# A change to a kernel

A Trainium2 kernel in raw Bass. Each change is traced through the code before it is run; then its result is given, and at the end why.

## The inputs

The reference program's inputs, by name, type and shape:

~~~text
x: float32 [32, 128, 144]
cond_1152: float32 [32, 144]
L0_cond_W_qkv: float32 [144, 432]
L0_cond_b_qkv: float32 [432]
L0_cond_W_proj: float32 [144, 144]
L0_cond_b_proj: float32 [144]
L0_cond_W_fc1: float32 [144, 576]
L0_cond_b_fc1: float32 [576]
L0_cond_W_fc2: float32 [576, 144]
L0_cond_b_fc2: float32 [144]
L0_cond_W_ada: float32 [144, 864]
L0_cond_b_ada: float32 [864]
L1_cond_w_adaln: float32 [144, 864]
L1_cond_b_adaln: float32 [864]
L1_cond_w_qkv: float32 [144, 432]
L1_cond_b_qkv: float32 [432]
L1_cond_w_proj: float32 [144, 144]
L1_cond_b_proj: float32 [144]
L1_cond_w_gate: float32 [144, 4]
L1_cond_w1: float32 [4, 144, 576]
L1_cond_b1: float32 [4, 576]
L1_cond_w2: float32 [4, 576, 144]
L1_cond_b2: float32 [4, 144]
L2_cond_ln1_w: float32 [144]
L2_cond_ln1_b: float32 [144]
L2_cond_wq: float32 [144, 144]
L2_cond_wk: float32 [144, 144]
L2_cond_wv: float32 [144, 144]
L2_cond_wo: float32 [144, 144]
L2_cond_wo_b: float32 [144]
L2_cond_ln2_w: float32 [144]
L2_cond_ln2_b: float32 [144]
L2_cond_fc1_w: float32 [144, 576]
L2_cond_fc1_b: float32 [576]
L2_cond_fc2_w: float32 [576, 144]
L2_cond_fc2_b: float32 [144]
L2_cond_ada_w: float32 [144, 864]
L2_cond_ada_b: float32 [864]
L3_cond_P: float32 [144, 64]
L3_cond_W: float32 [2016, 144]
L3_cond_b: float32 [2016]
~~~

## The kernel

This version passes the check below. Parts that the changes do not touch are left out, as marked.

~~~python
import numpy as np
import concourse.bass as bass
from concourse import mybir
from contextlib import ExitStack
F32 = mybir.dt.float32
F32R = mybir.dt.float32r
ALU = mybir.AluOpType
ACT = mybir.ActivationFunctionType
AX = mybir.AxisListType
NB, T, C = 32, 128, 144
NH, HD = 16, 9
LAYERS = 3
C0 = 128
C1 = C - C0 + 1
S3 = 3 * C1
XW = C0 + S3
G, HG, HP = 4, 4, 32
WQKV = 2 * G * 128 + C
WC = 3 * C
FF = 4 * C
NE = 4
EXPERTS = (1, NE, 1)
FTILES = ((5,), (5, 4, 5, 4), (5,))
FTOT = tuple(sum(f) for f in FTILES)
WM = (FF, NE * FF + NE, FF)
WMX = max(WM)
# ... lines 27 to 29 left out
MT = 4
NM = NB // MT
NP = NB // 2
NL = NP + MT // 2
RD = 64
# ... lines 35 to 38 left out
K_ID, K_MQ, K_MK, K_MH, K_MW, K_IOTA, K_EYE, K_SGN, K_LOW = 0, 128, 129, 130, 131, 132, 133, 197, 261
K_N = K_LOW + NE * NE
FWD, BWD = 15, 6
RADD = bass.bass_isa.ReduceOp.add
def wait(eng, sem, value):
    if isinstance(value, int) and value <= 0:
        return
    eng.wait_ge(sem, value)
def cut(start, size):
    return slice(start, start + size) if isinstance(start, int) else bass.ds(start, size)
def program(nc, d, out, gates_dram, skew_dram):
    ctx = ExitStack()
    with ctx:
        def sb(name, shape, dt=F32):
            return ctx.enter_context(nc.sbuf_tensor(name, shape, dt))
        def sem(name):
            return ctx.enter_context(nc.semaphore(name))
        X = sb("X", [128, NB * C])
        K = sb("K", [128, K_N])
        ident = K[:, K_ID:K_ID + 128]
# ... lines 59 to 68 left out
        Ahi, Alo = sb("Ahi", [C0, WC], F32R), sb("Alo", [C0, WC], F32R)
        AW3 = sb("AW3", [128, WC], F32R)
        Mhi, Mlo = sb("Mhi", [C0, WMX], F32R), sb("Mlo", [C0, WMX], F32R)
        MW3 = sb("MW3", [128, WMX], F32R)
        wp0, wp1 = sb("wp0", [C0, 2, C]), sb("wp1", [128, 2, C])
        A4 = sb("A4", [128, NHALF * RD])[:, :]
# ... lines 75 to 91 stand in the diff
        BIG = sb("BIG", [128, 10240 + 2 * WMX])
        VAf = sb("VA", [128, 4 * NH * HP + 32])
        VA = VAf[:, 0:4 * NH * HP].rearrange("p (b h w) -> p b h w", b=4, h=NH)
        def V_heads(slot):
            half = 8 * HP + HD + 1
            return VAf[:, slot * NH * HP:slot * NH * HP + 2 * half].rearrange("p (j n) -> p j n", j=2)[:, :, 0:8 * HP]\
                .rearrange("p j (h w) -> p j h w", w=HP)[:, :, :, 0:HD]
# ... lines 99 to 101 left out
        oT = BIG[:, 5410:5922].rearrange("p (b n) -> p b n", b=2)
# ... lines 103 to 124 left out
        qprod, qtau, qdiag = sb("qprod", [128, 2, C]), sb("qtau", [128, RD]), sb("qdiag", [128, RD])
        qs, qc = sb("qscalars", [128, 8]), sb("qexponents", [128, 2])
# ... lines 127 to 133 stand in the diff
        SW1 += [BIG[0:C1, 4608:5120], crow[0:C1, :, :].rearrange("p l c -> p (l c)")[:, 0:512],
                gate[0:C1, :, :].rearrange("p b c -> p (b c)")[:, 0:512], b2[0:C1, :, :].rearrange("p e c -> p (e c)")[:, 0:512]]
# ... lines 136 to 143 left out
        PS = [PSA[:, 0:512], PSA[:, 512:1024], PSB[:, 0:512], PSB[:, 512:1024]]
# ... lines 145 to 154 left out
            sem("columns_turned"), sem("columns_ready"))
        s_cln = sem("columns_steps")
        s_st0, s_var, s_ln = sem("first_stats"), sem("variance_ready"), sem("rstd_steps")
# ... lines 158 to 165 stand in the diff
        pv_done, ot_ev = sem("pv_done"), sem("ot_copied")
        otr_done, rs_done, norm_done = sem("o_back"), sem("rsum_done"), sem("o_normalised")
        ot2_done, oT_ev = sem("o_transposed"), sem("oT_copied")
# ... lines 169 to 176 left out
        g_tp, g_row = sem("router_product"), sem("router_rows_ready")
        m_gate = [sem("mlp_gate_loaded0"), sem("mlp_gate_loaded1")]
        q_ld, q_step, qr_done = sem("p_loaded"), sem("qr_step"), sem("u_ready")
        q_ps, q_at, q_row = sem("p_transposed"), sem("p_rows_ready"), [sem("column_broadcast0"), sem("column_broadcast1")]
# ... lines 181 to 187 left out
        def load_rows(eng, dst, rows, s):
            eng.dma_start(dst[0:C1 - 1, :], rows[C0:C, :]).then_inc(s, 16)
            eng.dma_start(dst[C1 - 1:C1, :], rows[C:C + 1, :]).then_inc(s, 16)
# ... lines 191 to 199 left out
        def n_h(l, mlp):
            return l * (NP + NM + 1) + mlp * (NP + 1)
# ... lines 202 to 209 left out
        def qkv_bank(pn, s):
            return PS[3 if pn % NP == 0 and s else 4]
        def turn_bank(pn, j):
            return PS[5 if j == 3 else 4]
        def tail_bank(b):
            return PS[3 if b == NB - 2 else 7]
        def compact(t, rows):
            qk = t[0:rows, 0:2 * G * 128].rearrange("p (h w) -> p h w", w=HP)[:, :, 0:HD]
# ... lines 218 to 223 stand in the diff
            sp.dma_start(ctmp[:, 0, :], d["cond_t"][0:C0, :]).then_inc(ld_cond, 16)
            sp.dma_start(ctmp[0:C - C0, 1, :], d["cond_t"][C0:C, :]).then_inc(ld_cond, 16)
            sp.dma_start(K[:, :], d["consts"]).then_inc(ld_cond, 16)
# ... lines 227 to 237 left out
            def load_wp(l):
                for n in range(NH):
                    h, at = 8 * (n % 2) + 4 * (n // 4 % 2) + 2 * (n // 8) + n // 2 % 2, HD * n
                    rows = max(0, min(HD, C0 - at))
                    if rows:
                        sp.dma_start(wp0[at:at + rows, l % 2, :], d[f"wp{l}"][HD * h:HD * h + rows, :]).then_inc(ld_wp, 16)
                    if rows < HD:
                        at = max(at, C0) - C0
                        sp.dma_start(wp1[at:at + HD - rows, l % 2, :], d[f"wp{l}"][HD * h + rows:HD * h + HD, :]).then_inc(ld_wp, 16)
                sp.dma_start(wp1[C - C0:C1, l % 2, :], d[f"wp{l}"][C:C + 1, :]).then_inc(ld_wp, 16)
# ... lines 248 to 252 left out
            sp.dma_start(lnc[0:S3, 4:8], d["ln_col"][C0:XW, :]).then_inc(ld_ln, 16)
# ... lines 254 to 257 left out
            for l in range(LAYERS):
# ... lines 259 to 261 left out
                wait(sp, f2_done, n_unit(l) * MT)
                nt = EXPERTS[l] * FT
                sp.dma_start(w2[:, 0:nt, :], d[f"w2_{l}"].rearrange("(t p) c -> p t c", p=128)).then_inc(ld_w2, 16)
                if l == 1:
                    sp.dma_start(b2[:, :, :].rearrange("p e c -> p (e c)"),
                                 d["b2_1"].rearrange("o e c -> o (e c)").broadcast_to([128, NE * C])).then_inc(ld_w2, 16)
# ... lines 268 to 271 left out
                def load_mlp_gate(m, par):
                    wait(sp, res_done, n_batch(l, 1) + MT * (m - 1) if m > 1 else n_batch(l, 0))
                    for s in range(MT):
                        sp.dma_start(mgate[:, par, s * C:(s + 1) * C],
                                     gates_dram[cut(MT * m + s, 1), (2 * l + 1) * C:(2 * l + 2) * C]
                                     .broadcast_to([128, C])).then_inc(m_gate[par], 16)
# ... lines 278 to 288 left out
                if l == 1:
                    for s in range(2):
                        sp.dma_start(P0[s * RD:(s + 1) * RD, :].rearrange("i (n j) -> i n j", n=NHALF),
                                     skew_dram[s * NHALF:(s + 1) * NHALF, :].rearrange("n (i j) -> i n j", i=RD)).then_inc(sk_ld, 16)
# ... lines 293 to 313 left out
        def _(dve):
            V = nc.vector
            V.memset(sc1[:, :], 1.0).then_inc(s_silu, 1)
# ... lines 317 to 322 stand in the diff
            dve.wait_ge(s_silu, 2)
            V.reciprocal(ctmp[:, 2, :], ctmp[:, 2, :])
# ... lines 325 to 328 left out
            for q in range(4):
                last = V.memset(onec[q * NB:(q + 1) * NB, :], float(q % 2))
# ... lines 331 to 337 stand in the diff
                dve.wait_ge(va_set, 2)
                for j in range(2):
                    at = j * (HD + 1) + HD
# ... lines 341 to 345 left out
            def columns(l, ps):
                dve.wait_ge(s_ct, 1 if l == 0 else LAYERS)
                V.tensor_copy(col0[:, l, :, :], ps[:, 0:128].rearrange("p (k n) -> p k n", k=4))
                V.tensor_copy(col1[:, l, :, :], ps[0:S3, 128:256].rearrange("p (k n) -> p k n", k=4)).then_inc(s_cev, 1)
# ... lines 350 to 367 left out
            def qkv_split(l):
# ... lines 369 to 371 left out
                hi, lo, w3 = (t[:, 0:2 * C].rearrange("p (h w) -> p h w", w=HD) for t in (Ahi, Alo, AW3))
                V.tensor_tensor(lo, qk, hi.bitcast(F32), ALU.subtract)
                V.tensor_tensor(Alo[:, 2 * C:WC], v, Ahi[:, 2 * C:WC].bitcast(F32), ALU.subtract).then_inc(a_split, 1)
# ... lines 375 to 378 left out
            def mlp_split(l, q):
# ... lines 380 to 383 left out
                V.tensor_tensor(Mlo[:, at], wr[:, at], Mhi[:, at].bitcast(F32), ALU.subtract).then_inc(m_split, 1)
# ... lines 385 to 420 left out
            def normalise(b, slot):
                mu, rs = mean[:, cut(b, 1)], rstd[:, cut(b, 1)]
                V.tensor_scalar(xh[:, slot, 0:C0], xb(b, 0, C0), mu, rs, ALU.subtract, ALU.mult)
# ... lines 424 to 433 stand in the diff
                dve.wait_ge(y_read, ny + 1)
                V.tensor_tensor(xb(b), xb(b), ytmp[:, b % 2, :], ALU.add).then_inc(x_new, 1)
                dve.wait_ge(x_new, n + 1)
                dve.wait_ge(s_const, 1)
                V.bn_stats(st6[:, cut(b, 1), :], xb(b)).then_inc(res_done, 1)
# ... lines 439 to 452 stand in the diff
                                    PSA[:, :].rearrange("p (r g k) -> p r g k", r=2, g=G),
                                    AX.X, ALU.max, negate=True).then_inc(max_done, 1)
                def max_row(b, u):
                    dve.wait_ge(mt_done, NB * l + b + 1)
                    q = Q[:, u // 2, :, (u % 2) * 128:(u % 2) * 128 + 128]
                    V.tensor_tensor(q, q.bitcast(F32), PS[5][:, 0:128].rearrange("p (o n) -> p o n", o=1).broadcast_to([128, G, 128]),
# ... lines 459 to 462 left out
                def inverse_sums(b, u):
                    dve.wait_ge(otr_done, NB * l + b + 1)
                    V.reciprocal(rsum[:, u % 2, :].rearrange("p (s j) -> p s j", j=2), back_heads(b)[:, :, :, HD]).then_inc(rs_done, 1)
# ... lines 466 to 473 left out
                def pair(i, dev=None, stats=None, late=None):
                    def at(lag):
                        return 0 <= i - lag < NB // 2
                    def step(k):
# ... lines 478 to 544 left out
                def passage(rows, low, ones):
# ... lines 546 to 565 left out
                return pair, qk_low, h_second, passage
            def mlp(l, nxt):
                if nxt:
                    next_pair, next_low, next_second, next_passage = nxt
                def mlp_rows(m, par, part=range(MT)):
                    for s in part:
                        normalise(MT * m + s, MT * par + s)
# ... lines 573 to 579 stand in the diff
                        rt[:, 0:16], rt[:, 16:80], rt[:, 80:144], rt[:, 144:160], rt[:, 160:176], rt[:, 176:192],
                        rt[:, 192:208], rt[:, 208:224], rt[:, 224:228], rt[:, 228:232], rt[:, 232:236], rt[:, 236:240],
                        rt[:, 240:256])
                    def q4(a):
                        return a.rearrange("p (s e j) -> p s e j", s=MT, e=NE)
                    lj = lg.rearrange("p (s o j) -> p s o j", s=MT, o=1).broadcast_to([128, MT, NE, NE])
                    le = lg.rearrange("p (s e o) -> p s e o", s=MT, o=1).broadcast_to([128, MT, NE, NE])
                    low = K[:, K_LOW:K_N].rearrange("p (o e j) -> p o e j", o=1, e=NE).broadcast_to([128, MT, NE, NE])
                    if not first:
                        dve.wait_ge(g_th, m + 1)
                        dve.wait_ge(g_steps, n0 + 10)
# ... lines 591 to 593 left out
                        dve.wait_ge(g_steps, n0 + 11)
                        V.tensor_tensor(cw, t0, t1, ALU.add).then_inc(g_steps, 1)
                        dve.wait_ge(g_steps, n0 + 12)
# ... lines 597 to 599 left out
                    dve.wait_ge(g_steps, n0 + 1)
                    V.tensor_tensor(q4(gt), lj, le, ALU.is_gt)
                    V.tensor_tensor(q4(eq), lj, le, ALU.is_equal).then_inc(g_steps, 1)
                    dve.wait_ge(g_steps, n0 + 2)
                    V.tensor_tensor(q4(eq), q4(eq), low, ALU.mult).then_inc(g_steps, 1)
                    dve.wait_ge(g_steps, n0 + 3)
                    V.tensor_tensor(gt, gt, eq, ALU.add).then_inc(g_steps, 1)
                    dve.wait_ge(g_steps, n0 + 4)
                    V.tensor_reduce(rk, gt.rearrange("p (a j) -> p a j", j=NE), AX.X, ALU.add).then_inc(g_steps, 1)
                    dve.wait_ge(g_steps, n0 + 5)
                    V.tensor_scalar(r0, rk, 0.0, 0.5, ALU.is_equal, ALU.mult)
                    V.tensor_scalar(r1, rk, 1.0, 0.5, ALU.is_equal, ALU.mult).then_inc(g_steps, 1)
                    dve.wait_ge(g_steps, n0 + 6)
                    V.tensor_tensor(t0, r0, lg, ALU.mult)
                    V.tensor_tensor(t1, r1, lg, ALU.mult).then_inc(g_steps, 1)
                    dve.wait_ge(g_steps, n0 + 7)
                    V.tensor_reduce(m0, t0.rearrange("p (s e) -> p s e", s=MT), AX.X, ALU.add)
                    V.tensor_reduce(m1, t1.rearrange("p (s e) -> p s e", s=MT), AX.X, ALU.add).then_inc(g_steps, 1)
                    dve.wait_ge(g_steps, n0 + 8)
                    V.tensor_tensor(df, m0, m1, ALU.subtract).then_inc(g_steps, 1)
# ... lines 620 to 673 left out
                def expert_sums(m, e, batches, gate_par=None, gr=None):
# ... lines 675 to 677 left out
                    for s in batches:
                        n = (n_unit(l) + EXPERTS[l] * m + e) * MT + s
                        ps = PS[6 + s % 2][:, 0:C]
# ... lines 681 to 701 left out
                def mlp_out(m, par, gr, part=range(MT)):
                    last_n = (n_unit(l) + EXPERTS[l] * (m + 1)) * MT
                    n0 = n_batch(l, 1) + MT * m
# ... lines 705 to 825 left out
            attentions = [attention(l) for l in range(LAYERS)]
            for l in range(LAYERS):
                pair, passage = attentions[l][0], attentions[l][3]
                rows, low, step, mlp_out = mlp(l, attentions[l + 1] if l + 1 < LAYERS else None)
# ... lines 830 to 860 left out
        def _(act):
            S = nc.scalar
            act.wait_ge(ld_cond, 48)
            S.activation(ctmp[:, 2, :], ctmp[:, 0, :], ACT.Exp, scale=-1.0).then_inc(s_e, 1)
            S.activation(ctmp[0:C - C0, 3, :], ctmp[0:C - C0, 1, :], ACT.Exp, scale=-1.0).then_inc(s_e, 1)
# ... lines 866 to 870 left out
            def column_rows(l, ps):
                act.wait_ge(s_cps, l + 1)
                S.activation(crow[:, l, :], ps[:, 0:XW], ACT.Identity, bias=onec[:, 0:1]).then_inc(s_crow, 1)
            column_rows(0, PS[0])
            act.wait_ge(q_ps, 1)
            S.activation(QA[:, :], PS[6][:, 0:C], ACT.Copy).then_inc(q_at, 1)
# ... lines 877 to 881 left out
            def mlp_cast(l, q):
# ... lines 883 to 887 left out
                S.activation(Mhi[:, at], wr[:, at], ACT.Copy).then_inc(m_cast, 1)
                S.activation(MW3[0:S3, at], wr3[:, at], ACT.Copy).then_inc(m_cast, 1)
            def qkv_cast(l):
                wr, wr3 = raw(WQKV)
                act.wait_ge(ld_wq, 112 * (l + 1))
                wait(act, qkv_ps, NB * l)
                for t, (qk, v) in ((Ahi, compact(wr, C0)), (AW3[0:S3, :], compact(wr3, S3))):
                    S.activation(t[:, 0:2 * C].rearrange("p (h w) -> p h w", w=HD), qk, ACT.Copy)
                    S.activation(t[:, 2 * C:WC], v, ACT.Copy).then_inc(a_cast, 1)
            def setup_rest():
# ... lines 898 to 901 left out
                S.activation(gate_rows, PS[6][:, 0:GT], ACT.Copy).then_inc(s_gev, 1)
            def skew_copies():
                act.wait_ge(sk_ps, 2)
                for h in range(2):
                    S.activation(SV[:, h * 512:(h + 1) * 512], PS[2 + h][:, :], ACT.Copy).then_inc(sk_ev, 1)
# ... lines 907 to 919 stand in the diff
                    act.wait_ge(hf_ready, n_h(l, 0) + P + 1)
                    if P >= 2:
# ... lines 922 to 930 stand in the diff
                    wait(act, qk_turn, 4 * pn - 2 + 2 * s if pn else 0)
                    if n < 2:
# ... lines 933 to 946 stand in the diff
                    wait(act, s2_done, 4 * (pn - 2) + 2 * s + 2)
                    S.activation((Q, KK)[j % 2][:, pn % 2, :, s * 128:(s + 1) * 128],
                                 turn_bank(pn, j)[:, :].rearrange("p (g n) -> p g n", g=G), ACT.Copy).then_inc(qk_rd, 1)
                def exps(b, u, a):
                    act.wait_ge(s2_done, 2 * (NB * l + b) + 2 - a)
                    if b == 0:
                        wait(act, f2_done, n_unit(l) * MT)
                    if l == 1 and b == 0:
                        act.wait_ge(sk_st, 64)
                    wait(act, pv_done, NB * l + b - 1)
                    S.activation(PT[:, u % 2, a, :], PSB[:, :], ACT.Exp, scale=float(HD) ** -0.5).then_inc(exp_done, 1)
                def out_copy(b, u):
                    n = NB * l + b
                    act.wait_ge(pv_done, n + 1)
                    wait(act, otr_done, n - 1)
                    S.activation(OTs[:, u % 2, :], PS[6][:, 0:256], ACT.Copy).then_inc(ot_ev, 1)
                def oT_copy(b, u):
# ... lines 964 to 971 stand in the diff
                    e, o, pn = 2 * i, 2 * i + 1, NP * l + i
# ... lines 973 to 980 stand in the diff
                        oT_copy(e - 4, e % 2)
                    if last:
                        exps(o - 2, o % 2, 1)
                    if at(0):
                        qk_copy(pn, 2)
                    if at(1):
                        out_copy(e - 2, e % 2)
                    if at(0):
# ... lines 989 to 995 stand in the diff
                        oT_copy(o - 4, o % 2)
                    if at(-1):
                        qk_copy(pn + 1, 0)
# ... lines 999 to 1010 left out
                def passage(gelus, modulate, cast):
# ... lines 1012 to 1019 left out
                    gelus(0, 0, 0, range(1, 2))
                    modulate(1, range(2))
                    out_copy(b + 3, 1)
                    oT_copy(b + 2, 0)
                    gelus(0, 0, 0, range(2, 4))
# ... lines 1025 to 1038 stand in the diff
                gelu = ACT.Gelu if l == 2 else ACT.Gelu_apprx_tanh
                def mlp_modulate(m, part=range(MT)):
# ... lines 1041 to 1059 stand in the diff
                def gelus(m, par, e, part=None):
                    j0 = sum(FTILES[l][:e])
                    for j in range(j0, j0 + FTILES[l][e]) if part is None else part:
                        n = n_f1(l) + FTOT[l] * m + j
                        act.wait_ge(f1_done, n + 1)
                        if m:
                            wait(act, f2_done, (n_unit(l) + (4 * (m - 1) + 2 + e // 2 * 2 if l == 1 else m - 1)) * MT)
# ... lines 1067 to 1070 left out
                        S.activation(hm[0:rows, slot, :], PS[(par * FTOT[l] + j) % 2][0:rows, :], gelu).then_inc(gelu_done, 1)
                def mlp_step(m, par):
# ... lines 1073 to 1076 left out
                    act.wait_ge(g_tp, m + 1)
                    S.activation(logits, PS[2][0:NE, :], ACT.Copy).then_inc(g_row, 1)
# ... lines 1079 to 1081 left out
                    S.activation(rt[:, 236:240], rt[:, 232:236], ACT.Tanh).then_inc(g_th, 1)
# ... lines 1083 to 1093 left out
                def x_copy(q):
                    act.wait_ge(t_ps, q + 1)
                    wait(act, z_ps, q - 1)
                    at = (q % 2) * 512
                    S.activation(xT0[:, at:at + 512], PS[2][:, :], ACT.Copy)
                    S.activation(xT1[:, at:at + 512], PS[3][0:C - C0, :], ACT.Copy).then_inc(t_ev, 1)
# ... lines 1100 to 1139 left out
            attentions = [attention(l) for l in range(LAYERS)]
            qkv_cast(0)
            for l in range(LAYERS):
                pair = attentions[l][0]
                gelus, modulate, cast, step = mlp(l, attentions[l + 1] if l + 1 < LAYERS else None)
                if l == 0:
                    pair(-2)
                    pair(-1)
                for i in range(NP):
# ... lines 1149 to 1155 stand in the diff
        def _(pe):
            mm = nc.tensor.matmul
            def column_products(l, ps):
                for src, s, first in ((AC0, sc0, True), (AC1, sc1, False)):
                    for kind in range(4):
                        last = mm(ps[kind * NB:(kind + 1) * NB, 0:XW], s[:, :], src[l][:, kind * XW:(kind + 1) * XW],
                                  start=first, stop=not first)
                last.then_inc(s_cps, 1)
            def columns_turn(l, ps):
                pe.wait_ge(s_crow, l + 1)
                nc.tensor.transpose(ps[:, 0:128], crow[:, l, 0:C0], ident)
                nc.tensor.transpose(ps[0:S3, 128:256], crow[:, l, C0:XW], ident).then_inc(s_ct, 1)
# ... lines 1168 to 1185 left out
            column_products(0, PS[0])
            pe.wait_ge(q_ld, 64)
# ... lines 1188 to 1196 stand in the diff
                        a, b = b, a
                    last = mm(o, a, b, start=(k == 0), stop=(k == 3))
                return last
            def attention(l):
                def turn(P, par):
                    pe.wait_ge(xh_ready, n_batch(l, 0) + 2 * P + (4 if P == NL - 1 else 2))
                    if P < 2:
                        wait(pe, hf_ready, n_h(l, 0) + P)
                    else:
                        pe.wait_ge(mrow, NB * l + 2 * P - 3)
# ... lines 1207 to 1211 left out
                def qkv_product(P, s):
                    pn = NP * l + P
                    pe.wait_ge(h_ready, n_h(l, 0) + P + 1)
                    if P:
                        pe.wait_ge(qk_rd, 4 * pn - 1 + 3 * s)
                    else:
                        wait(pe, qk_rd, 4 * pn)
# ... lines 1219 to 1237 stand in the diff
                        wait(pe, max_done, 2 * (NB * l + b1) + a)
                    if b2 is not None:
                        pe.wait_ge(mrow, NB * l + b2 + 1)
                        wait(pe, exp_done, 2 * (NB * l + b2) + a)
                    for g in range(G):
                        for r in range(2):
                            if b1 is not None:
                                rows, q0, par = slice(HP * (2 * a + r), HP * (2 * a + r + 1)), (b1 % 2) * 128, b1 // 2 % 2
                                one = mm(PS[r][:, g * 128:(g + 1) * 128], Q[rows, par, g, q0:q0 + 128],
                                         KK[rows, par, g, q0:q0 + 128], start=True, stop=True)
                                if g == G - 1 and r == 1:
                                    one.then_inc(s1_done, 1)
# ... lines 1250 to 1256 left out
                def pv(b, u, a):
# ... lines 1258 to 1260 left out
                    if a == 1:
                        wait(pe, ot_ev, n)
                        pe.wait_ge(v_ev, n + 1)
# ... lines 1264 to 1271 left out
                def max_turn(b):
                    pe.wait_ge(max_done, 2 * (NB * l + b + 1))
                    if b % 2 == 0:
                        pe.wait_ge(qk_rd, 4 * (NP * l + b // 2 + 1))
                    else:
                        pe.wait_ge(hf_ready, n_h(l, 0) + b // 2 + 3)
                    nc.tensor.transpose(PS[5][:, 0:128], nmax, ident).then_inc(mt_done, 1)
# ... lines 1279 to 1296 left out
                def pair(i):
                    def at(lag):
                        return 0 <= i - lag < NB // 2
# ... lines 1300 to 1349 left out
                def passage(first, turn_rows):
# ... lines 1351 to 1360 left out
                    pe.wait_ge(h_ready, n_h(l, 0) + NL)
# ... lines 1362 to 1379 left out
            def mlp(l, nxt):
                if nxt:
                    next_pair, next_turn, next_product, next_qk, next_passage = nxt
                def turn_rows(m, par):
                    pe.wait_ge(xh_ready, n_batch(l, 1) + MT * (m + 1))
                    pe.wait_ge(hf_ready, n_h(l, 1) + m)
                    if m == 1:
                        pe.wait_ge(mrow, NB * (l + 1))
                        pe.wait_ge(qk_rd, 4 * NP * (l + 1))
                    for s in range(MT):
                        slot = MT * par + s
                        nc.tensor.transpose(PS[5][:, s * 128:(s + 1) * 128], xh[:, slot, 0:C0], ident)
                        last = nc.tensor.transpose(PS[4][0:S3, s * 128:(s + 1) * 128], xh[:, slot, C0:XW], ident)
                    last.then_inc(xt_done, 1)
                def first(m, par, e, part=None):
                    j0 = sum(FTILES[l][:e])
                    for j in range(j0, j0 + FTILES[l][e]) if part is None else (j0 + part,):
                        n = n_f1(l) + FTOT[l] * m + j
# ... lines 1398 to 1404 stand in the diff
                    k = at - (at > 4)
                    if not 0 < m < NM or at == 4 or k >= 4 + 2 * SQUARINGS:
# ... lines 1407 to 1415 left out
                    for half in range(2):
                        for n in range(NHALF // 2):
                            at = n * RD
                            for s in range(2):
                                rows, bank = slice(s * RD, (s + 1) * RD), (half + s) % 2
                                here = slice(bank * 512 + at, bank * 512 + at + RD)
                                last = mm(PS[2 + bank][rows, at:at + RD], a[rows, here], b[rows, here], start=True, stop=True)
                    last.then_inc(r_ps, 1)
# ... lines 1424 to 1430 stand in the diff
                        last = nc.tensor.transpose(PS[2][:, s * NE:(s + 1) * NE], logits[:, s * 128:(s + 1) * 128], ident[0:NE, 0:NE])
                    last.then_inc(g_ps, 1)
                def second(m, par, e, part=None):
                    t0 = (9 * e) // 2
                    pe.wait_ge(gelu_done, n_f1(l) + FTOT[l] * m + min(t0 + FT, FTOT[l]))
                    for s in range(MT) if part is None else (part,):
# ... lines 1437 to 1439 left out
                        wait(pe, acc_done, n - 1)
# ... lines 1441 to 1447 left out
                def mlp_step(m, par):
                    if m:
                        pe.wait_ge(h_ready, n_h(l, 1) + m + 1)
# ... lines 1451 to 1554 left out
            attentions = [attention(l) for l in range(LAYERS)]
            for l in range(LAYERS):
                pair = attentions[l][0]
                first, turn_rows, step = mlp(l, attentions[l + 1] if l + 1 < LAYERS else None)
# ... lines 1559 to 1565 left out
                for i in range(NP):
                    if i == 0:
                        pe.wait_ge(va_zero, 2)
                        pe.wait_ge(va_set, 1 if l < 2 else 3)
                        wait(pe, gelu_done, n_f1(l))
                    if i == 1:
                        pe.wait_ge(ld_wp, 288 * (l + 1))
                        wait(pe, acc_done, n_unit(l) * MT)
# ... lines 1574 to 1586 left out
        def _(pool):
            R = nc.gpsimd
            for k in range(2):
                pool.dma_start(QP[:, 0, k * RD:(k + 1) * RD], d["P"][0:C0, :]).then_inc(q_ld, 16)
                pool.dma_start(QP[0:C - C0, 1, k * RD:(k + 1) * RD], d["P"][C0:C, :]).then_inc(q_ld, 16)
            R.memset(UT[:, RD:C], 0.0)
            R.memset(qc[:, 0:1], 0.5)
            R.memset(qc[:, 1:2], -1.0).then_inc(q_step, 1)
# ... lines 1595 to 1605 stand in the diff
                at = j * (HD + 1) + HD
                last = R.memset(VA[:, :, 8 * j:8 * j + 8, at:at + 1], 1.0)
            last.then_inc(va_zero, 1)
            pool.wait_ge(q_step, 2)
            pool.wait_ge(q_at, 1)
# ... lines 1611 to 1710 left out
        for kind in (0, 1, 3, 4):
# ... lines 1712 to 1746 left out
        at = (e % 2) * 64
# ... lines 1748 to 1772 left out
~~~

## The check

Each version is built for the chip and then run in the instruction-level simulator with its race detector on. The run must end, and the outputs must be finite and agree with the reference within bounds. A version can fail by a data race, a semaphore race, a deadlock, NaN or inf, wrong values, a read of memory that it has not written, or a refusal by the build. The simulator fills memory that was never written with NaN and refuses most reads of bytes that still belong to an earlier tile. The race detector takes semaphore waits and drains, with what follows from them, as order. Queue order serves between TensorE's matmuls and transposes, except in the row-tile case below; on another engine it does not order a compute instruction's write after an earlier compute instruction's read, whatever the distance. It also counts as data races, when nothing orders them, two engines on one PSUM bank and 32-partition quadrant, reads included; two matmuls from different row tiles of one tiling mode into one bank and quadrant; and two Pool instructions in which different Q7 cores both read or both write the same 16 partitions, the cores being counted from each operand's start partition. A wait on an engine's compute instruction covers its earlier compute instructions. Most reads of SBUF or PSUM bytes last written under another tensor's name are refused, padding included.

## Change 1, to the kernel above

~~~diff
--- before.py
+++ after.py
@@ -75,17 +75,25 @@
         w2 = sb("w2", [128, NE * FT, C])
         b2 = sb("b2", [128, NE, C])
         xh = sb("xh", [128, 2 * MT, XW])
-        hf = sb("hf", [128, MT * 128])
-        hs = sb("hs", [S3, MT * 128])
-        hshi = sb("hshi", [S3, MT * 128], F32R)
-        hhi, hlo = sb("hhi", [128, 2, MT * 128], F32R), sb("hlo", [128, 2, MT * 128], F32R)
+        HB = MT * 128
+        hfs = sb("hfs", [128, 2 * HB])
+        hhs = sb("hhs", [128, 3 * HB], F32R)
+        hlo = sb("hlo", [128, 2, HB], F32R)
         h3 = sb("h3", [128, 2, MT * 128], F32R)
         Q = sb("Q", [128, 2, G, 256], F32R)
         KK = sb("KK", [128, 2, G, 256], F32R)
-        qtf = sb("qt", [128, 2 * 2 * NH * HP + HP], F32R)
-        qt = qtf[:, 0:2 * 2 * NH * HP].rearrange("p (s k h w) -> p s k h w", s=2, k=2, h=NH)
-        qt_dup = [qtf[:, at:at + 2 * 521].rearrange("p (k r) -> p k r", k=2)[:, :, 0:NH * HP]
-                  .rearrange("p k (h w) -> p k h w", h=NH)[:, :, :, 0:HD] for at in (HD, 2 * NH * HP + HD)]
+        QS = NH * HP
+        QK = QS + HP
+        qtf = sb("qt", [128, 2 * (QK + QS) + 2 * HP], F32R)
+        def qt_heads(s, q_at, k_at, width):
+            step, at = QK + k_at - q_at, s * (QK + QS) + q_at
+            return qtf[:, at:at + 2 * step].rearrange("p (k r) -> p k r", k=2)[:, :, 0:QS]\
+                .rearrange("p k (h w) -> p k h w", h=NH)[:, :, :, 0:width]
+        qt_high = [qt_heads(s, 0, HD, 2 * HD) for s in range(2)]
+        qt_low = [qt_heads(s, 2 * HD, 0, HD) for s in range(2)]
+        def qt_block(s, k, g):
+            at = s * (QK + QS) + k * QK + g * HG * HP
+            return qtf[:, at:at + HG * HP]
         gate = sb("gate", [128, 4, C])
         ytmp = sb("ytmp", [128, 2, C])
         mgate = sb("mgate", [128, 2, MT * C])
@@ -127,7 +135,7 @@
         qtree = [sb(f"qtree{n}", [128, 2, n]) for n in (72, 36, 18, 9, 4, 2, 1)]
         v_rows = skew_dram.rearrange("a b -> (a b)")[0:RD * C].rearrange("(k c) -> k c", c=C)
         QP = qprod[:, :, 0:2 * RD]
-        QU, qupd = sb("QU", [128, 2, RD]), sb("qupdate", [128, C])
+        QU, qupd = sb("QU", [128, 2, RD]), qtree[0][:, :, :].rearrange("p n c -> p (n c)")
         SKH = RD * RD // 2
         SW0 = (BIG[:, 2560:2560 + SKH], BIG[:, RAW0 + 2 * WQKV:RAW0 + 2 * WQKV + SKH])
         SW1 = [w2f[:, FT * C + n * 512:FT * C + (n + 1) * 512] for n in range(4)]
@@ -158,8 +166,8 @@
         xh_ready, xt_done = sem("xh_ready"), sem("xt_done")
         hf_ready, hhi_ready, h_ready = sem("hf_ready"), sem("hhi_ready"), sem("h_ready")
         qkv_ps, qk_hi, qk_lo, v_ev, va_set = (sem("qkv_product"), sem("qk_high"), sem("qk_low"), sem("v_ready"), sem("va_set"))
-        h3_set, va_zero = sem("h3_set"), sem("values_cleared")
-        qk_turn, qk_rd, qk_dup, qt_set = sem("qk_turned"), sem("qk_ready"), sem("qk_doubled"), sem("qt_set")
+        h3_set, va_zero, s_hfs = sem("h3_set"), sem("values_cleared"), sem("modulated_cleared")
+        qk_turn, qk_rd, qt_set = sem("qk_turned"), sem("qk_ready"), sem("qt_set")
         s1_done, max_done = sem("s1_done"), sem("max_done")
         mt_done, mrow = sem("max_transposed"), sem("max_row_written")
         s2_done, exp_done = sem("s2_done"), sem("exp_done")
@@ -218,6 +226,13 @@
             return qk, t[0:rows, 2 * G * 128:WQKV]
         def xb(b, lo=0, hi=C):
             return X[:, cut(b * C + lo, hi - lo)]
+        def pair_at(P):
+            if P >= NP:
+                n0 = 256 * (P - NP)
+                return (n0, HB + n0), (n0, HB + n0)
+            return ((0, 256), (256, HB)) if P % 2 == 0 else ((HB + 256, HB), (2 * HB, HB + 256))
+        def group_at(par):
+            return ((0, HB), (0, HB)) if par == 0 else ((HB, 0), (2 * HB, HB))
         block = ctx.enter_context(nc.Block())
         @block.sync
         def _(sp):
@@ -317,6 +332,7 @@
             V.memset(AW3[:, :].bitcast(F32), 0.0)
             V.memset(wp1[:, :, :], 0.0).then_inc(s_const, 1)
             V.memset(xh[:, :, :], 1.0)
+            V.memset(hfs[:, :], 0.0).then_inc(s_hfs, 1)
             dve.wait_ge(s_e, 2)
             V.tensor_scalar(ctmp[:, 2, :], ctmp[:, 2, :], 1.0, None, ALU.add)
             V.tensor_scalar(ctmp[0:C - C0, 3, :], ctmp[0:C - C0, 3, :], 1.0, None, ALU.add).then_inc(s_silu, 1)
@@ -331,7 +347,6 @@
             last.then_inc(s_const, 1)
             def constant_parts():
                 V.memset(nmax, 0.0)
-                V.memset(oT[:, :, :], 0.0)
                 V.memset(oq[:, :, C:C + 1], 1.0).then_inc(va_set, 1)
             def values_clear():
                 V.memset(VA[:, :, :, :], 0.0).then_inc(va_set, 1)
@@ -424,10 +439,11 @@
                 tail = xh[:, slot, C0:XW].rearrange("p (k c) -> p k c", k=3)[:, :, 0:C1 - 1]
                 src = xb(b, C0, C).rearrange("p (o c) -> p o c", o=1).broadcast_to([128, 3, C1 - 1])
                 V.tensor_scalar(tail, src, mu, rs, ALU.subtract, ALU.mult).then_inc(xh_ready, 1)
-            def low_parts(par, n0, n1):
-                V.tensor_tensor(hlo[:, par, n0:n1], hf[:, n0:n1], hhi[:, par, n0:n1].bitcast(F32), ALU.subtract)
-                V.scalar_tensor_tensor(h3[0:S3, par, n0:n1], hshi[:, n0:n1].bitcast(F32), K[0:S3, K_MH:K_MH + 1], hs[:, n0:n1],
-                                       ALU.mult, ALU.add).then_inc(h_ready, 1)
+            def low_parts(at, par, n0, n):
+                (f, t), (hi, thi) = at
+                V.tensor_tensor(hlo[:, par, n0:n0 + n], hfs[:, f:f + n], hhs[:, hi:hi + n].bitcast(F32), ALU.subtract)
+                V.scalar_tensor_tensor(h3[0:S3, par, n0:n0 + n], hhs[0:S3, thi:thi + n].bitcast(F32), K[0:S3, K_MH:K_MH + 1],
+                                       hfs[0:S3, t:t + n], ALU.mult, ALU.add).then_inc(h_ready, 1)
             def gated(y_ps, g, b):
                 V.tensor_tensor(ytmp[:, b % 2, :], y_ps, g, ALU.mult).then_inc(y_read, 1)
             def added(ny, n, b):
@@ -439,14 +455,11 @@
             def attention(l):
                 def h_second(P):
                     dve.wait_ge(hhi_ready, n_h(l, 0) + P + 1)
-                    n0 = 256 * (P == NP + 1)
-                    low_parts(0 if P >= NP else P % 2, n0, n0 + 256)
+                    low_parts(pair_at(P), 0 if P >= NP else P % 2, 256 * (P == NP + 1), 256)
                 def qk_low(pn, s):
-                    dve.wait_ge(v_ev, 2 * pn + s + 1)
+                    dve.wait_ge(qk_hi, 2 * pn + s + 1)
                     ps = qkv_bank(pn, s)[:, 0:2 * C].rearrange("p (k h w) -> p k h w", k=2, h=NH)
-                    for k, at in ((0, 2 * HD), (1, HD)):
-                        last = V.tensor_tensor(qt[:, s, k, :, at:at + HD], ps[:, k], qt[:, s, k, :, 0:HD].bitcast(F32), ALU.subtract)
-                    last.then_inc(qk_lo, 1)
+                    V.tensor_tensor(qt_low[s], ps, qt_high[s][:, :, :, 0:HD].bitcast(F32), ALU.subtract).then_inc(qk_lo, 1)
                 def row_max(b, a):
                     dve.wait_ge(s1_done, 2 * (NB * l + b) + a + 1)
                     V.tensor_reduce(nmax.rearrange("p (s w) -> p s w", w=HP)[:, 2 * a:2 * a + 2, 3 * HD:3 * HD + G],
@@ -573,7 +586,7 @@
                 def mlp_low(m, par):
                     dve.wait_ge(hhi_ready, n_h(l, 1) + m + 1)
                     wait(dve, f1_done, n_f1(l) + FTOT[l] * (m - 1))
-                    low_parts(par, 0, 512)
+                    low_parts(group_at(par), par, 0, HB)
                 def router(m, first):
                     n0 = 12 * m
                     lg, gt, eq, rk, r0, r1, t0, t1, m0, m1, df, th, cw = (
@@ -907,13 +920,15 @@
             def attention(l):
                 def h_modulate(P):
                     act.wait_ge(xt_done, n_h(l, 0) + P + 1)
-                    wait(act, h_ready, n_h(l, 0) + P)
-                    n0, kind = 256 * (P == NP + 1), 2 * (P >= NP)
+                    wait(act, h_ready, n_h(l, 0) + (max(P - 1, 0) if P < NP else P))
+                    if n_h(l, 0) + P == 0:
+                        act.wait_ge(s_hfs, 1)
+                    (f, t), kind = pair_at(P)[0], 2 * (P >= NP)
                     for s in range(2):
                         b = (2 * P + s) % NB
-                        S.activation(hf[:, n0 + s * 128:n0 + (s + 1) * 128], PS[5][:, s * 128:(s + 1) * 128], ACT.Identity,
+                        S.activation(hfs[:, f + s * 128:f + (s + 1) * 128], PS[5][:, s * 128:(s + 1) * 128], ACT.Identity,
                                      scale=col0[:, l, kind + 1, b:b + 1], bias=col0[:, l, kind, b:b + 1])
-                        last = S.activation(hs[:, n0 + s * 128:n0 + (s + 1) * 128], PS[5][0:S3, 256 + s * 128:256 + (s + 1) * 128],
+                        last = S.activation(hfs[0:S3, t + s * 128:t + (s + 1) * 128], PS[5][0:S3, 256 + s * 128:256 + (s + 1) * 128],
                                             ACT.Identity, scale=col1[:, l, kind + 1, b:b + 1], bias=col1[:, l, kind, b:b + 1])
                     last.then_inc(hf_ready, 1)
                 def h_high(P):
@@ -922,9 +937,13 @@
                         act.wait_ge(qkv_ps, 2 * (NP * l + min(P, NP) - 1))
                     else:
                         wait(act, f1_done, n_f1(l) - FTOT[l - 1] * (1 - P))
-                    n0 = 256 * (P == NP + 1)
-                    S.activation(hhi[:, 0 if P >= NP else P % 2, n0:n0 + 256], hf[:, n0:n0 + 256], ACT.Copy)
-                    S.activation(hshi[:, n0:n0 + 256], hs[:, n0:n0 + 256], ACT.Copy).then_inc(hhi_ready, 1)
+                    (f, t), (hi, thi) = pair_at(P)
+                    if P >= NP:
+                        S.activation(hhs[:, hi:hi + 256], hfs[:, f:f + 256], ACT.Copy)
+                        S.activation(hhs[0:S3, thi:thi + 256], hfs[0:S3, t:t + 256], ACT.Copy).then_inc(hhi_ready, 1)
+                    else:
+                        S.activation(hhs[:, min(hi, thi):min(hi, thi) + 512], hfs[:, min(f, t):min(f, t) + 512], ACT.Copy)\
+                            .then_inc(hhi_ready, 1)
                 def qkv_high(pn, s):
                     n, ps = 2 * pn + s, qkv_bank(pn, s)
                     act.wait_ge(qkv_ps, n + 1)
@@ -933,14 +952,10 @@
                         act.wait_ge(qt_set, 2)
                     if pn % NP == 0:
                         act.wait_ge(va_zero, 1) if l < 2 else act.wait_ge(va_set, 2)
-                    src = ps[:, 0:2 * C].rearrange("p (k h w) -> p k h w", k=2, h=NH)
-                    S.activation(qt[:, s, :, :, 0:HD], src, ACT.Copy).then_inc(qk_hi, 1)
+                    src = ps[:, 0:2 * C].rearrange("p (k h o w) -> p k h o w", k=2, h=NH, o=1).broadcast_to([128, 2, NH, 2, HD])
+                    S.activation(qt_high[s].rearrange("p k h (o w) -> p k h o w", o=2), src, ACT.Copy).then_inc(qk_hi, 1)
                     S.activation(V_heads(n % 4), ps[:, 2 * C:WC].rearrange("p (j h w) -> p j h w", j=2, h=8), ACT.Copy)\
                         .then_inc(v_ev, 1)
-                def qk_double(pn, s):
-                    n = 2 * pn + s
-                    act.wait_ge(qk_hi, n + 1)
-                    S.activation(qt_dup[s], qt[:, s, :, :, 0:HD].bitcast(F32), ACT.Copy).then_inc(qk_dup, 1)
                 def qk_copy(pn, j):
                     s, n = j // 2, 4 * pn + j
                     act.wait_ge(qk_turn, n + 1)
@@ -964,8 +979,7 @@
                     n = NB * l + b
                     act.wait_ge(ot2_done, n + 1)
                     wait(act, y_done, n - 1)
-                    S.activation(oT[:, u % 2, 0:128], tail_bank(b)[:, 0:128], ACT.Copy)
-                    S.activation(oT[0:C1, u % 2, 128:256], tail_bank(b)[0:C1, 128:256], ACT.Copy).then_inc(oT_ev, 1)
+                    S.activation(oT[:, u % 2, :], tail_bank(b)[:, 0:256], ACT.Copy).then_inc(oT_ev, 1)
                 def pair(i, rest=None):
                     def at(lag):
                         return 0 <= i - lag < NB // 2
@@ -973,8 +987,6 @@
                     last = 0 <= o - 2 < NB
                     if 0 <= i + 1 < NL:
                         h_high(i + 1)
-                    if at(0):
-                        qk_double(pn, 1)
                     if rest:
                         rest()
                     if at(2):
@@ -989,7 +1001,6 @@
                         qk_copy(pn, 3)
                     if at(-1):
                         qkv_high(pn + 1, 0)
-                        qk_double(pn + 1, 0)
                     if last:
                         exps(o - 2, o % 2, 0)
                     if 0 <= o - 4 < NB:
@@ -1025,14 +1036,13 @@
                     modulate(1, range(2, MT))
                     oT_copy(b + 3, 1)
                     cast(1, 1)
-                return pair, h_modulate, h_high, qkv_high, qk_double, qk_copy, passage
+                return pair, h_modulate, h_high, qkv_high, qk_copy, passage
             def mlp(l, nxt):
                 if nxt:
-                    next_pair, next_modulate, next_high, next_qkv_high, next_double, next_copy, next_passage = nxt
+                    next_pair, next_modulate, next_high, next_qkv_high, next_copy, next_passage = nxt
                 def next_first():
                     for s in range(2):
                         next_qkv_high(NP * (l + 1), s)
-                    next_double(NP * (l + 1), 0)
                     for j in range(2):
                         next_copy(NP * (l + 1), j)
                     next_modulate(1)
@@ -1041,19 +1051,20 @@
                     if part[0] == 0:
                         act.wait_ge(xt_done, n_h(l, 1) + m + 1)
                         wait(act, h_ready, n_h(l, 1) + m)
+                    f, t = group_at(m % 2)[0]
                     for s in part:
                         b, at = MT * m + s, slice(s * 128, (s + 1) * 128)
-                        S.activation(hf[:, at], PS[5][:, at], ACT.Identity,
+                        S.activation(hfs[:, f + s * 128:f + (s + 1) * 128], PS[5][:, at], ACT.Identity,
                                      scale=col0[:, l, 3, cut(b, 1)], bias=col0[:, l, 2, cut(b, 1)])
-                        last = S.activation(hs[:, at], PS[4][0:S3, at], ACT.Identity,
+                        last = S.activation(hfs[0:S3, t + s * 128:t + (s + 1) * 128], PS[4][0:S3, at], ACT.Identity,
                                             scale=col1[:, l, 3, cut(b, 1)], bias=col1[:, l, 2, cut(b, 1)])
                     if part[-1] == MT - 1:
                         last.then_inc(hf_ready, 1)
                 def mlp_cast_h(m, par):
                     act.wait_ge(hf_ready, n_h(l, 1) + m + 1)
                     wait(act, f1_done, n_f1(l) + FTOT[l] * (m - 1))
-                    S.activation(hhi[:, par, :], hf[:, :], ACT.Copy)
-                    S.activation(hshi[:, :], hs[:, :], ACT.Copy).then_inc(hhi_ready, 1)
+                    hi = par * HB
+                    S.activation(hhs[:, hi:hi + 2 * HB], hfs[:, :], ACT.Copy).then_inc(hhi_ready, 1)
                 def mlp_high(m, par):
                     mlp_modulate(m)
                     mlp_cast_h(m, par)
@@ -1149,7 +1160,7 @@
                     pair(i, rest=setup_rest if l == 0 and i == 0 else None)
                     if i in (2, 3, 4, 5):
                         mlp_cast(l, i - 2)
-                attentions[l][6](gelus, modulate, cast)
+                attentions[l][5](gelus, modulate, cast)
                 for m in range(NM + 2 * (l == LAYERS - 1)):
                     step(m, m % 2)
         @block.tensor
@@ -1188,9 +1199,10 @@
             nc.tensor.transpose(PS[6][:, 0:C0], QP[:, 0, :], ident)
             nc.tensor.transpose(PS[6][:, C0:C], QP[0:C - C0, 1, :], ident[0:C - C0, 0:C - C0]).then_inc(q_ps, 1)
             columns_turn(0, PS[1])
-            def split_product(o, weights, w, par, n0, n, weights_moving=False):
+            def split_product(o, weights, w, hi, par, n0, n, weights_moving=False):
                 high, low, stacked = weights
-                pairs = ((high[:, w], hhi[:, par, n0:n0 + n]), (low[:, w], hhi[:, par, n0:n0 + n]),
+                hhi = hhs[:, hi + n0:hi + n0 + n]
+                pairs = ((high[:, w], hhi), (low[:, w], hhi),
                          (high[:, w], hlo[:, par, n0:n0 + n]), (stacked[:, w], h3[:, par, n0:n0 + n]))
                 for k, (a, b) in enumerate(pairs):
                     if weights_moving:
@@ -1219,19 +1231,19 @@
                         pe.wait_ge(a_split, 2 * l + 2)
                         if l == 1 and s == 1:
                             pe.wait_ge(sk_ev, 2)
-                    split_product(qkv_bank(pn, s)[:, 0:WC], (Ahi, Alo, AW3), slice(0, WC), P % 2, s * 128, 128,
+                    split_product(qkv_bank(pn, s)[:, 0:WC], (Ahi, Alo, AW3), slice(0, WC), pair_at(P)[1][0], P % 2, s * 128, 128,
                                   weights_moving=True).then_inc(qkv_ps, 1)
                 def qk_turned(P, j):
                     pn, s = NP * l + P, j // 2
                     pe.wait_ge(qk_lo, 2 * pn + s + 1)
-                    pe.wait_ge(qk_dup, 2 * pn + s + 1)
+                    pe.wait_ge(v_ev, 2 * pn + s + 1)
                     if j == 1 or j == 2:
                         pe.wait_ge(qk_rd, 4 * pn + j)
                     elif j == 3:
                         pe.wait_ge(mrow, NB * l + 2 * P) if P else pe.wait_ge(hf_ready, n_h(l, 0) + 2)
                     for g in range(G):
                         last = nc.tensor.transpose(turn_bank(pn, j)[:, g * 128:(g + 1) * 128],
-                                                   qt[:, s, j % 2, 4 * g:4 * g + 4, :].rearrange("p h w -> p (h w)").bitcast(F32), ident)
+                                                   qt_block(s, j % 2, g).bitcast(F32), ident)
                     last.then_inc(qk_turn, 1)
                 def scores(b1, b2, a):
                     if b1 is not None:
@@ -1398,7 +1410,7 @@
                         wait(pe, gelu_done, n - 1)
                         rows = 64 if l != 1 and j == 4 else 128
                         w0 = 128 * j
-                        split_product(PS[(par * FTOT[l] + j) % 2][0:rows, :], (Mhi, Mlo, MW3), slice(w0, w0 + rows), par, 0, 512)\
+                        split_product(PS[(par * FTOT[l] + j) % 2][0:rows, :], (Mhi, Mlo, MW3), slice(w0, w0 + rows), group_at(par)[1][0], par, 0, 512)\
                             .then_inc(f1_done, 1)
                 def exponent(m, w):
                     at = 3 * (m - 1) + w
@@ -1424,7 +1436,7 @@
                 def router(m, par):
                     if m > 1:
                         pe.wait_ge(r_ev, 6 if m == 2 else n_exp(min(3 * (m - 1) - 1, 4 + 2 * SQUARINGS) - 1))
-                    split_product(PS[2][0:NE, :], (Mhi, Mlo, MW3), slice(NE * FF, WM[1]), par, 0, 512).then_inc(g_tp, 1)
+                    split_product(PS[2][0:NE, :], (Mhi, Mlo, MW3), slice(NE * FF, WM[1]), group_at(par)[1][0], par, 0, 512).then_inc(g_tp, 1)
                 def router_turn(m):
                     pe.wait_ge(g_row, m + 1)
                     for s in range(MT):
@@ -1595,11 +1607,13 @@
             pool.wait_ge(ld_cond, 48)
             R.tensor_scalar(UT[:, 0:RD], K[:, K_SGN:K_SGN + RD], 0.0, None, ALU.is_equal).then_inc(q_step, 1)
             R.memset(h3[:, :, :].bitcast(F32), 0.0).then_inc(h3_set, 1)
-            R.memset(qt[:, :, :, :, :].bitcast(F32), 0.0).then_inc(qt_set, 1)
+            R.memset(qtf[:, :].bitcast(F32), 0.0).then_inc(qt_set, 1)
             R.memset(VA[:, :, :, :], 0.0).then_inc(va_zero, 1)
             pool.wait_ge(qt_set, 1)
             for g in range(G):
-                last = R.memset(qt[:, :, 1, HG * g:HG * g + HG, 3 * HD + g:3 * HD + g + 1].bitcast(F32), 1.0)
+                for s in range(2):
+                    one = qt_block(s, 1, g).rearrange("p (h w) -> p h w", h=HG)[:, :, 3 * HD + g:3 * HD + g + 1]
+                    last = R.memset(one.bitcast(F32), 1.0)
             last.then_inc(qt_set, 1)
             pool.wait_ge(va_zero, 1)
             for j in range(2):
~~~

### Trace

1. Hunks in order.
- `hf`, `hs`, `hshi`, `hhi` become `hfs` [128,1024] and `hhs` [128,1536]. `qtf` grows from 2080 to 2176 columns, with views `qt_high`, `qt_low`, `qt_block`.
- `qupd` moves onto `qtree[0]` ([128,2,72], 144 columns).
- Semaphore `s_hfs` is added and `qk_dup` is removed.
- `pair_at` and `group_at` give the offsets.
- DVE: memset of `hfs`; the memset of `oT` goes; `low_parts` is re-indexed; `qk_low` waits on `qk_hi` instead of `v_ev` and is one instruction.
- ACT: `h_modulate` has a looser `h_ready` wait; `h_high` is one copy for P < NP; `qkv_high` writes both copies; `qk_double` goes; `oT_copy` reads all 128 partitions of `tail_bank(b)[:, 0:256]`; `mlp_cast_h` is one copy.
- PE: `split_product` takes `hi`; `qk_turned` waits on `v_ev` instead of `qk_dup`.
- Pool: memsets on `qtf`.

2. Layout of `qtf`. QS = 512, QK = 544, slot stride 1056.
- `qt_high[s]`: step 553, so Q columns 0:18 of each head, K at 553 = 544+9, columns 9:27.
- `qt_low[s]`: start 18, step 526, so Q columns 18:27, K at 544, columns 0:9.
- Q is [hi, hi, lo] and K is [lo, hi, hi]. The products are hi·lo, hi·hi, lo·hi. The old layout, Q [hi, hi, lo] and K [hi, lo, hi], gave the same three.
- Bounds for s=1: 1056+1106 = 2162 and 1074+1052 = 2126, both within 2176.
- K head 15 ends at 553+480+18 = 1051, short of 1056. The ones at columns 27..30 of K blocks are untouched.
- `qt_high[s][..., 0:HD]` is the hi part for both k, so the subtraction pairs correctly.

3. Operand shapes in `qkv_high`. Is the new activation encodable?
- Output `p k h o w`: steps 553, 32, 9, 1 with counts 2, 16, 2, 9. Here (o w) is a contiguous 18.
- Input: k step 144, h step 9, o step 0, w step 1. Here (k h) merges into 32 × step 9.
- Each side reduces to three free dims on its own; a common unmerged form needs four.
- The Trainium skill page "SBUF — State Buffer" speaks of a 4-D tensor layout of step and count pairs per operand. It does not say how many free dims an activation takes. A refusal is possible and cannot be shown from the printed lines.
- `qt_low[s]`, `ps` and the hi view have three free dims each, with one PSUM input, which is legal.

4. `qk_low` against `qkv_high` on `qkv_bank(pn, s)`. `qkv_high` issues two activations on that bank.
- The first reads `ps[:, 0:2 * C]` and carries `.then_inc(qk_hi, 1)`.
- The second reads `ps[:, 2 * C:WC]` into `V_heads` and carries `.then_inc(v_ev, 1)`.
- WC = 432 columns fit in one 512-column bank, over all four quadrants.
- The old `dve.wait_ge(v_ev, 2 * pn + s + 1)` put the DVE read after both. The new `dve.wait_ge(qk_hi, 2 * pn + s + 1)` covers only the first.

5. First trip, pn=0, s=0, bank PS[4].
- ACT finishes the Q/K copy and `qk_hi` = 1.
- DVE then reads PS[4][:, 0:288] while ACT may be reading PS[4][:, 288:432].
- For s=1 the bank is PS[3] with `qk_hi` = 2, in the same form. Middle trip pn=7, s=1: PS[4], `qk_hi` = 16. Last trip pn=47, s=1: `qk_hi` = 96.
- The Trainium skill page "PSUM — Partial Sum Buffer" states that a ScalarE read and a VectorE read of one bank and quadrant collide even on disjoint columns. The check counts such a pair as a data race.

6. Does another wait order the two reads?
- `qk_low` has no other wait.
- The new `pe.wait_ge(v_ev, ...)` holds only TensorE, which also waits on `qk_lo`. It orders PE after both reads and does not order them against each other.
- ACT does not wait on `qk_lo` between its two activations.
- An earlier DVE wait would have to cover an ACT instruction after the V copy. The ACT work that follows is `qk_copy`, which waits on `qk_turn`, hence on `qk_lo`, so it cannot serve for s=0's own pair. In steady state `exps(o - 2, ...)` follows `qkv_high(pn + 1, 0)`.
- The DVE `pair` order (lines 478 to 544) is left out. No printed line orders the two reads, so the pair stands unordered from the first `qkv_high` of layer 0.

7. `hfs` and `hhs` in attention.
- Even P: `hfs` main 0:256, tail 256:512; `hhs` hi 256:512, tail 512:768. The copy maps `hfs[0:512]` to `hhs[256:768]`, which matches.
- Odd P: f=768, t=512, hi=1024, thi=768. The copy maps `hfs[512:1024]` to `hhs[768:1280]`, so tail goes to 768 and main to 1024, which matches.
- The parities are disjoint, so `h_ready ≥ P-1` suffices: `low_parts` of P-2 is done, and it waited on `hhi_ready`, which covers `h_high(P-2)`.
- P=16 waits on 16 and writes 0:256 and 512:768. P=17 waits on 17 and writes 256:512 and 768:1024.
- `h_high(16)` overwrites `hhs[0:51, 512:768]`, last read by `low_parts(14)`, which that same wait covers.
- Partitions 51..127 of tail columns are read by the wide copy. The `hfs` memset writes them first, and `act.wait_ge(s_hfs, 1)` orders it at P=0.

8. MLP groups.
- par=0 copies `hfs` to `hhs[0:1024]`: hi 0, tail 512. par=1 has main at 512 and tail at 0, copied to `hhs[512:1536]`: tail 512, hi 1024. Both match `group_at`.
- The shared middle 512:1024 is read only by `low_parts(m-1)`, covered by `h_ready ≥ n_h+m` in `mlp_modulate`.
- The hi region of group m-2 is covered by the `f1_done` wait.
- Next layer, P=0 writes `hhs[256:768]` (group 6 hi) after `f1_done` at `n_f1(l) - FTOT`. P=1 writes 768:1280 (group 7 hi) after the full count. These close.

9. `oT_copy` now reads rows 17..127 of columns 128:256 of PS[7] or PS[3]. The PE writers of those bytes are left out, so whether they were written earlier cannot be traced. This read first comes at `oT_copy(0)`, two pairs after step 5.

10. `qupd` aliases `qtree[0]` under one name. Its uses (lines 1611 to 1710) are left out. SBUF space: `hfs`+`hhs` equal the 2560 columns removed, `qtf` adds 384 bytes and `qupd` frees 576.

11. Removed waits. `qk_double` waited on `qk_hi` and raised `qk_dup`; PE's `v_ev` wait covers the earlier Q/K copy on ACT. Pool's ones follow `pool.wait_ge(qt_set, 1)`, all on the same partitions, and `qt_set` still reaches 2.

12. Weighing. A build refusal of the broadcast activation would come first but is not shown. The bank conflict of steps 4 to 6 recurs on every `qkv_high` and arises before the first `oT_copy` read. The forecast is a data race between ScalarE's V copy and VectorE's `qk_low` on `qkv_bank`.

Verdict before the run: it fails with a data race (chance of passing: 6 in 100).

### Result

The version failed with a data race.

~~~text
PsumBankConflict: PSUM bank conflict (core 0): DVE READ(PS4) and the earlier Activation READ(PS4) both use PSUM bank 4, partitions 0-31, and nothing orders them: the earlier instruction is Activation instruction #31 and engine DVE is only synchronized with Activation instructions through #30.
Prior Instruction I-5158 : ACT Activation out=[dt.float32@VA_set:[[2080, 128], [266, 2], [32, 8], [1, 9]]] in=[dt.float32@PS4_set+288:[[512, 128], [1, 144]], 0, 1, 0] func=ActivationFunctionType.Copy  update:S[v_ready]++1
Current Instruction I-791 : DVE TensorTensor wait:S[qk_high]>=1 out=[dt.float32r@qt_set+18:[[2176, 128], [526, 2], [32, 16], [1, 9]]] in=[dt.float32@PS4_set:[[512, 128], [1, 288]], dt.float32@qt_set:[[2176, 128], [553, 2], [32, 16], [1, 9]]] op=AluOpType.subtract  update:S[qk_low]++1
~~~

## Trying a fix

Steps 4 to 6 found it: I-5158 is the V copy that raises `v_ev`, Activation #31, and I-791 is `qk_low`, whose `qk_hi` wait covers only #30. The repair here orders DVE after #31; waiting on `v_ev` there covers both copies, for every bank.

~~~diff
--- before.py
+++ after.py
@@ -458,5 +458,5 @@
                     low_parts(pair_at(P), 0 if P >= NP else P % 2, 256 * (P == NP + 1), 256)
                 def qk_low(pn, s):
-                    dve.wait_ge(qk_hi, 2 * pn + s + 1)
+                    dve.wait_ge(v_ev, 2 * pn + s + 1)
                     ps = qkv_bank(pn, s)[:, 0:2 * C].rearrange("p (k h w) -> p k h w", k=2, h=NH)
                     V.tensor_tensor(qt_low[s], ps, qt_high[s][:, :, :, 0:HD].bitcast(F32), ALU.subtract).then_inc(qk_lo, 1)
~~~

The V copy follows the Q/K copy on ScalarE, so the `v_ev` count orders both before the DVE read. This is the wait the passing kernel had, and `v_ev` still rises once per `qkv_high`, so no deadlock follows. The risk is a fault hidden until now: `oT_copy` reads partitions 17 to 127 of columns 128:256 of `tail_bank(b)`, whose writers are left out. The `qupd` alias is a smaller risk. Chance of passing: 80 in 100.

The patched version passed the check.

The run confirms that the race is gone and that nothing it hid fails the check; the patched version was not run on a chip. This is a cure, which gives up running the subtraction beside the V copy. The increment of `qk_hi` now serves no printed wait, and `pe.wait_ge(v_ev, 2 * pn + s + 1)` in `qk_turned` is already implied by `qk_lo`.

## Why change 1 failed

The rule comes from the Trainium skill page "PSUM — Partial Sum Buffer": two engines on one bank and quadrant at once collide, read against read and on disjoint columns too. Both reads also stand in the passing kernel, where `dve.wait_ge(v_ev, 2 * pn + s + 1)` ordered them. On a chip an overlap raises `PSUM_COLLISION` and the reads mostly return wrong data, so the harm is real; whether these two instructions overlap there is not run.

The trace in hindsight. One count in step 9 is false: `qkv_high(pn + 1, 0)` stands under `at(-1)`, so step 5's pair arises in `pair(-1)`, and `oT_copy(e - 4, e % 2)` under `at(2)` first runs in `pair(2)`, three pairs later and not two. The order of the two, and so the forecast, is unchanged. Steps 4 and 5 decided it. Step 6 rested on the left-out DVE `pair` order; the message confirms for the first pair that VectorE had no later ScalarE wait. Step 6 also asks too much where it wants a wait that covers an ACT instruction after the V copy: one that covers the V copy itself, as the patch's does, is enough. The message also shows the steps 553 and 526 of step 2. The step 3 doubt is settled: the build accepted the broadcast activation, and the patched version keeps it and passes. Steps 9 and 10 rested on left-out lines (the writers of `tail_bank`, the uses of `qupd`); the patched version leaves both parts of the change in place, and the check found no fault in them. A simulator pass settles nothing about the chip.

To carry over. When a wait before a PSUM access moves to an earlier increment by the other engine, list every access that engine makes to the same bank and quadrant after that increment. Each needs an order against the access, from this wait or another, even where both are reads of disjoint columns.
